# A change to a kernel

A Trainium2 kernel in raw Bass. Each change is traced through the code before it is run; then its result is given, and at the end why.

## The inputs

From the reference program:

~~~python
kernel_name = 'mk_gnn_preln_d2_gnn_r64_0b1a18'
~~~

The reference program's inputs, by name, type and shape:

~~~text
x: float32 [50000, 128]
src: int32 [12500]
dst: int32 [12500]
edge_attr_128: float32 [12500, 128]
edge_weight: float32 [12500]
L0_gnn_W_weight: float32 [128, 128]
L0_gnn_W_bias: float32 [128]
L1_gnn_W: float32 [4, 128, 128]
L1_gnn_We: float32 [4, 128, 128]
L1_gnn_att_src: float32 [4, 128]
L1_gnn_att_dst: float32 [4, 128]
L1_gnn_att_edge: float32 [4, 128]
L1_gnn_bias: float32 [4, 128]
L1_gnn_ln_gamma: float32 [4, 128]
L1_gnn_ln_beta: float32 [4, 128]
~~~

## The kernel

This version passes the check below. Parts that the changes do not touch are left out, as marked.

~~~python
import concourse.bass as bass
from concourse import mybir
from contextlib import ExitStack
F32 = mybir.dt.float32
I32 = mybir.dt.int32
BF16 = mybir.dt.bfloat16
ALU = mybir.AluOpType
ACT = mybir.ActivationFunctionType
AX = mybir.AxisListType
D = 128
N = 50000
E = 12500
L = 4
P = 125
C = E // P
Q = 4
# ... lines 17 to 24 stand in the diff
BIG = 1e30
NOWHERE = 1 << 23
SHARES = [8, 3, 3, 3, 3]
def gnn_kernel(nc, x, src, dst, ea, ew, w0, b0, wg, we, att_s, att_d, att_e, bg, gamma, beta, out):
    ctx = ExitStack()
    with ctx:
        ctx.enter_context(nc.allow_non_contiguous_dma(reason="a few hundred single elements, once"))
        def sb(name, shape, dt=F32):
            return ctx.enter_context(nc.sbuf_tensor(name, shape, dt))
        def sem(name):
            return ctx.enter_context(nc.semaphore(name))
        class Signal:
            def __init__(self, name):
                self.s, self.base = sem(name), 0
            def at(self, n):
                return self.s, self.base + n
        signals = {}
        def signal(*names):
            for n in names:
                if n not in signals:
                    signals[n] = Signal(n)
            got = [signals[n] for n in names]
            return got if len(got) > 1 else got[0]
        S = sb("S", [P, C, D])
        T = sb("T", [P, C, D])
        R = sb("R", [P, C + 1, D])
        X = R[:, 1:1 + 2 * DS * Q, :].rearrange("p (b r) f -> p b r f", b=2)
        YB = sb("Y", [D, DS, Q, D])
        Y = YB[0:P, :, :, :]
        XT = sb("XT", [D, NS, Q * P])
# ... lines 55 to 62 left out
        GC = sb("GC", [D, L])
        BC = sb("BC", [D, L])
        G3 = sb("G3", [P, D])
        B3 = sb("B3", [P, D])
# ... lines 67 to 76 left out
        keep, knext, rep, first, last, pen, penf, cont = (cols(n) for n in (
            "keep", "knext", "rep", "first", "last", "pen", "penf", "cont"))
        srcI, dstI, repI = (cols(n, I32) for n in ("srcI", "dstI", "repI"))
        wE, lg, ls, run, mx, tmp, alpha, aself, isq = (cols(n) for n in (
            "wE", "lg", "ls", "run", "mx", "tmp", "alpha", "aself", "isq"))
        AE = sb("AE", [P, C, L])
        AL = sb("AL", [P, C, L])
        INFO = sb("INFO", [P, C, 2])
        INFG = sb("INFG", [P, C, 2])
        SCS = sb("SCS", [P, C, 2])
        SCT = sb("SCT", [P, C, 2])
        st = sb("st", [P, 4, Q, 6])
        mv = sb("mv", [P, DS, Q, 2])
        rt = sb("rt", [P, DS, Q])
        nm = sb("nm", [P, DS, Q])
# ... lines 92 to 97 stand in the diff
        def tiles_of(bank):
            return bank[:, :].rearrange("p (a f) -> p a f", a=Q)
        PT, PZ = banks[0:4], [tiles_of(b) for b in banks[4:8]]
        DPT, DPZ = banks[0:3], [tiles_of(b) for b in banks[3:8]]
        info_t = nc.dram_tensor("info_t", [N, 2], F32, kind="Internal").ap()
        row_t = nc.dram_tensor("row_t", [E, D], F32, kind="Internal").ap()
# ... lines 104 to 111 stand in the diff
        class Chain:
            def __init__(self, dve, name, per=0):
                self.dve, self.done, self.per, self.n, self.base = dve, signal(name), per, 0, 0
            def turn(self, i):
                self.base, self.n = i * self.per, 0
            def add(self, ins):
                ins.then_inc(self.done.s, 1)
                self.n += 1
            def wait(self):
                self.dve.wait_ge(*self.done.at(self.base + self.n))
# ... lines 122 to 124 left out
            def end(self, total=None):
                self.done.base += self.base + self.n if total is None else total
# ... lines 127 to 131 left out
        def roots(v, s):
            return nc.scalar.activation(rt[:, s, :], v, ACT.Sqrt, bias=epsc[:, 0:1])
        def wide(v, n=Q):
            return v.unsqueeze(2).broadcast_to([P, n, D])
        def transposes(ps, tiles):
            for a, t in enumerate(tiles):
                ins = nc.tensor.transpose(ps[:, a * P:(a + 1) * P], t, ident[0:P, 0:P])
            return ins
        def products(pz, xt, w, bias):
# ... lines 141 to 148 left out
        def gather(pool, to, idx, table, rows, done):
            pool.indirect_dma_start(to, None, table, bass.IndirectOffsetOnAxis(ap=idx, axis=0),
                                    bounds_check=rows - 1, oob_is_err=False).then_inc(done, 16)
        def scatter(pool, table, idx, rows, frm, done):
            pool.indirect_dma_start(table, bass.IndirectOffsetOnAxis(ap=idx, axis=0), frm, None,
                                    bounds_check=rows - 1, oob_is_err=False).then_inc(done, 16)
# ... lines 155 to 189 left out
        with nc.Block() as block:
            @block.sync
            def _(sp):
                for a, b in ((WR, wg.rearrange("l k j -> k l j")), (WER, we.rearrange("l k j -> k l j")),
# ... lines 194 to 199 left out
                    sp.dma_start(a, b).then_inc(s_w, 16)
                dv = dst.rearrange("(p c) -> p c", p=P)
                sp.wait_ge(s_halo, 1)
                sp.dma_start(DH[:, 1:C + 1], dv).then_inc(s_meta, 16)
                sp.dma_start(DH[1:P, 0:1], dv[0:P - 1, C - 1:C]).then_inc(s_meta, 16)
                sp.dma_start(DH[0:P - 1, C + 1:C + 2], dv[1:P, 0:1]).then_inc(s_meta, 16)
                sp.dma_start(wE[:, :], ew.rearrange("(p c) -> p c", p=P)).then_inc(s_meta, 16)
                sp.dma_start(srcI[:, :], src.rearrange("(p c) -> p c", p=P)).then_inc(s_idx, 16)
                sp.dma_start(dstI[:, :], dv).then_inc(s_idx, 16)
                sp.wait_ge(s_bs, 1)
# ... lines 210 to 229 left out
            def _(pool):
# ... lines 231 to 240 left out
                nc.gpsimd.affine_select(out=MF[:, :], in_=MF[:, :], compare_op=ALU.is_gt, fill=0.0,
                                        base=0, pattern=[[1, P]], channel_multiplier=-1)
                nc.gpsimd.affine_select(out=MB[:, :], in_=MB[:, :], compare_op=ALU.is_gt, fill=0.0,
                                        base=0, pattern=[[-1, P]], channel_multiplier=1)
# ... lines 245 to 363 left out
        XSRC_EARLY = C // 2
        with nc.Block() as block:
# ... lines 366 to 370 left out
            def _(dve):
# ... lines 372 to 376 left out
                nc.vector.tensor_scalar(lg[:, :], run[:, :], 1.0, None, ALU.max).then_inc(s_degm, 1)
# ... lines 378 to 392 left out
            def _(pe):
# ... lines 394 to 396 left out
                def transpose(g):
                    if g >= 2:
                        pe.wait_ge(s_eac, g - 1)
                    transposes(PT[g % 2], [R[:, 1 + g * Q + a, :] for a in range(Q)]).then_inc(s_eaT, 1)
                transpose(0)
                for g in range(EG):
# ... lines 403 to 407 left out
                    for a in range(Q):
                        ins = nc.tensor.matmul(PZ[g % 2][0:P, 0, a * L:(a + 1) * L],
                                               XT[:, g % 2, a * P:(a + 1) * P], VE[:, :], start=True, stop=True)
# ... lines 411 to 414 left out
                                     stop=True).then_inc(seg.carried.s, 1)
            @block.scalar
            def _(act):
                act.wait_ge(s_degm, 1)
                nc.scalar.activation(ls[:, :], lg[:, :], ACT.Sqrt).then_inc(s_degr, 1)
                for g in range(EG):
                    act.wait_ge(s_eaT, g + 1)
                    if g >= 2:
# ... lines 423 to 647 stand in the diff
            def slot(t, u):
                for offset, op in (then if then and t >= HALF else ops):
                    if 0 <= t - offset < items:
                        op(t - offset, (u - offset) % NS)
            end = items + max(offset for offset, _ in ops)
            if unrolled:
                for t in range(end):
                    slot(t, t % NS)
                return
            head = -(-max(offset for offset, _ in ops) // NS) or 1
            for t in range(head * NS):
                slot(t, t % NS)
            parts = [(head, HALF // NS, ops), (HALF // NS, items // NS, then)] if then else [
                (head, items // NS, ops)]
            for first_turn, turns, part in parts:
# ... lines 663 to 686 left out
        class Norm:
# ... lines 688 to 696 left out
            def statistics(self, n, r):
                v = self.frm(n, r)
                take_wait(self.t + r % 2 * 2)
                for a in range(Q):
                    ins = nc.vector.bn_stats(self.st[:, r % 2, a, :], v[:, a, :])
                ins.then_inc(self.counted, 1)
            def aggregate(self, n, r):
                self.dve.wait_ge(self.counted, n + 1)
                take_wait(self.t + r % 2 * 2 + 1)
                for a in range(Q):
                    ins = nc.vector.bn_aggr(self.mv[:, r, a, :], self.st[:, r % 2, a, :])
                ins.then_inc(self.aggregated, 1)
            def root(self, act, n, r):
                act.wait_ge(self.aggregated, n + 1)
                nc.scalar.activation(self.rt[:, r, :], self.mv[:, r, :, 1], ACT.Sqrt,
                                     bias=epsc[:, 0:1]).then_inc(self.rooted, 1)
            def invert(self, n, r):
                self.dve.wait_ge(self.rooted, n + 1)
                nc.vector.reciprocal(self.rr[:, r, :], self.rt[:, r, :]).then_inc(self.inverted, 1)
            def scale(self, n, r):
                self.dve.wait_ge(self.inverted, n + 1)
                nc.vector.scalar_tensor_tensor(self.nm[:, r, :], self.mv[:, r, :, 0], -1.0, self.rr[:, r, :],
                                               ALU.mult, ALU.mult).then_inc(self.scaled, 1)
            def normal_scalar(self, act, n, r):
                act.wait_ge(self.scaled, n + 1)
                v, o = self.frm(n, r), self.to(n, r)
                for a in range(self.k):
                    ins = nc.scalar.activation(o[:, a, :], v[:, a, :], ACT.Identity,
                                               bias=self.nm[:, r, a:a + 1], scale=self.rr[:, r, a:a + 1])
# ... lines 726 to 734 left out
            def wait(self, eng, n):
                eng.wait_ge(self.by_scalar, n + 1)
                if self.k < Q:
                    eng.wait_ge(self.by_vector, n + 1)
        def carry_in(parts):
# ... lines 740 to 760 left out
            brought.base += 1
            copied.base += 1
            ended.base += parts - 1
        s_iscat = sem("info_scattered")
        s_igat = sem("info_gathered")
        def first_moves(pool, a, b):
            for m in range(a + XSRC_EARLY, b + XSRC_EARLY):
                step, c = divmod(m, C)
                if step == 0:
                    gather_x(pool, S, srcI, c, c + 1, s_xsrc)
                elif step == 1:
                    scatter(pool, info_t, repI[:, c:c + 1], N, INFO[:, c, :], s_iscat)
                elif step == 2:
                    gather_x(pool, T, dstI, c, c + 1, s_xdst)
                else:
# ... lines 776 to 782 stand in the diff
            sem("convS_" + n) for n in ("transposed", "xt_ready", "product_done", "message_ready",
                                        "bias_added", "slope_ready", "leaky_ready", "run_done", "x1_ready"))
        ln1 = Norm("convS_ln1", lambda n, r: group(S, n), lambda n, r: Y[:, r, :, :], 2, 0)
        ln2 = Norm("convS_ln2", lambda n, r: group(S, n), lambda n, r: group(S, n), 2, 1)
        def rows_free(eng, n):
            if not isinstance(n, int) or n >= NS:
                eng.wait_ge(x1_ready, n - (NS - 1))
        with nc.Block() as block:
            @block.tensor
            def _(pe):
                def transpose(n, r):
                    ln1.wait(pe, n)
                    transposes(PT[r], [Y[:, r, a, :] for a in range(Q)]).then_inc(t_done, 1)
                def product(n, r):
                    pe.wait_ge(xt_ready, n + 1)
                    products(PZ[r], XT[:, r, :], W0[:, :], None).then_inc(z_done, 1)
# ... lines 799 to 804 left out
            def _(act):
                act.wait_ge(s_alpha, 1)
                def copy_transposed(n, r):
                    act.wait_ge(t_done, n + 1)
                    nc.scalar.activation(XT[:, r, :], PT[r][:, 0:Q * P], ACT.Relu).then_inc(xt_ready, 1)
                def message(n, r):
                    act.wait_ge(z_done, n + 1)
                    for a in range(Q):
                        ins = nc.scalar.activation(column(R, n, a, 1), PZ[r][0:P, a, :], ACT.Copy,
                                                   scale=scalar_of(alpha, n, a))
                    ins.then_inc(m_ready, 1)
                def slope(n, r):
                    act.wait_ge(biased, n + 1)
                    nc.scalar.mul(Y[:, r, :, :], PZ[r][0:P, :, :], 0.01).then_inc(slope_ready, 1)
                def normalise_part(n, r):
                    rows_free(act, n)
                    ln1.normal_scalar(act, n, r)
# ... lines 822 to 826 left out
            def _(pool):
                def residual(n, r):
                    pool.wait_ge(leaky_ready, n + 1)
                    nc.gpsimd.tensor_tensor(group(S, n), group(S, n), Y[:, r, :, :], ALU.add).then_inc(x1_ready, 1)
                staggered(pool, G, [(0, residual)], unrolled=True)
            @block.vector
            def _(dve):
# ... lines 834 to 837 left out
                def run(a):
                    def step(n, r):
                        if a == 0:
                            dve.wait_ge(m_ready, n + 1)
                        if a or not isinstance(n, int) or n:
                            dve.wait_ge(run_done, n * Q + a)
                        run_on(n, a).then_inc(run_done, 1)
                    return step
                def normalise_part(n, r):
                    rows_free(dve, n)
                    ln1.normal_vector(n, r)
                def leak(n, r):
                    dve.wait_ge(slope_ready, n + 1)
# ... lines 851 to 859 left out
        carry_in(parts=1)
        t_done2, xt_ready2, z_done2, carried2, summed2, leaky_ready2, x1_ready2 = (
            sem("convT_" + n) for n in ("transposed", "xt_ready", "product_done", "carried_added", "sum_ready",
# ... lines 863 to 869 left out
        def rows_free2(eng, n):
            if not isinstance(n, int) or n >= NS:
                eng.wait_ge(x1_ready2, n - (NS - 1))
        with nc.Block() as block:
            @block.sync
            def _(sp):
                for i in range(STORES):
                    c0, c1 = i * STORE * Q, (i + 1) * STORE * Q
                    ln4.wait(sp, (i + 1) * STORE - 1)
                    dma2(sp, x1_v[:, c0:c1, :], R[:, c0 + 1:c1 + 1, :], s_x1)
                    dma2(sp, row_v[:, c0:c1, :], T[:, c0:c1, :], s_rows)
                sp.wait_ge(s_x1, 32 * STORES)
                sp.wait_ge(s_rows, 32 * STORES)
            @block.tensor
            def _(pe):
                def transpose(n, r):
                    ln3.wait(pe, n)
                    transposes(PT[r], [Y[:, r, a, :] for a in range(Q)]).then_inc(t_done2, 1)
                def product(n, r):
                    pe.wait_ge(xt_ready2, n + 1)
                    products(PZ[r], XT[:, r, :], W0[:, :], L).then_inc(z_done2, 1)
                staggered(pe, G, [(3, product), (2, transpose)])
            @block.scalar
            def _(act):
                def copy_transposed(n, r):
                    act.wait_ge(t_done2, n + 1)
                    nc.scalar.activation(XT[:, r, :], PT[r][:, 0:Q * P], ACT.Relu).then_inc(xt_ready2, 1)
                def normalise(n, r):
                    rows_free2(act, n)
                    ln3.normal_scalar(act, n, r)
# ... lines 900 to 931 left out
        s_refresh = sem("s_refreshed")
        def refresh(pool, a, b):
# ... lines 934 to 941 left out
        def attention(l):
            final = l == L - 1
            t_done, xt_ready, z_done, sq_ready, var_ready, rt_ready, copied, inverted, freed, scored = signal(
                "transposed", "xt_ready", "product_done", "squares_ready", "variance_ready", "root_ready",
                "message_copied", "root_inverted", "stream_freed", "scored")
            with nc.Block() as block:
                @block.tensor
                def _(pe):
                    def transpose(n, r):
                        buf, g = (S, T)[r % 2], n // 2
                        if n >= NS:
                            pe.wait_ge(*freed.at(n - NS + 1))
                        transposes(PT[r], [buf[:, g * Q + a, :] for a in range(Q)]).then_inc(t_done.s, 1)
                    def product(n, r):
                        pe.wait_ge(*xt_ready.at(n + 1))
                        if r % 2 == 0 and n >= NS:
                            pe.wait_ge(*copied.at(n - NS + 2))
                        products(PZ[r], XT[:, r, :], WC[:, l, :], l).then_inc(z_done.s, 1)
# ... lines 960 to 970 left out
                def _(act):
                    def copy_transposed(n, r):
                        act.wait_ge(*t_done.at(n + 1))
                        if l == 0:
                            ins = nc.scalar.activation(XT[:, r, :], PT[r][:, 0:Q * P], ACT.Relu)
                        else:
                            ins = nc.scalar.activation(XT[:, r, :], PT[r][:, 0:Q * P], ACT.Identity,
                                                       bias=BC[:, l - 1:l], scale=GC[:, l - 1:l])
                        ins.then_inc(xt_ready.s, 1)
# ... lines 980 to 987 left out
                    def root(n, r):
                        if r % 2 or final:
                            return
                        act.wait_ge(*var_ready.at(n + 2))
                        roots(ss[:, r, :], r).then_inc(rt_ready.s, 2)
                    staggered(act, 2 * G, [(3, root), (0, copy_transposed), (2, message)], unrolled=False)
                @block.vector
                def _(dve):
                    def measure(n, r):
# ... lines 997 to 1029 left out
                    def op(o, a, b, f):
                        ch.link(nc.vector.tensor_tensor(o[:, :], a, b, f))
# ... lines 1032 to 1070 left out
            with nc.Block() as block:
                @block.scalar
                def _(act):
                    def weigh(n, r):
                        for a in BOTH if not isinstance(n, int) or n < HALF else range(Q):
                            ins = nc.scalar.activation(column(R, n, a, 1), column(R, n, a, 1), ACT.Copy,
                                                       scale=scalar_of(alpha, n, a))
# ... lines 1078 to 1081 left out
                def _(dve):
# ... lines 1083 to 1095 left out
                    def run(n, r):
                        dve.wait_ge(*weighted.at(n + 1))
                        for a in range(Q):
                            step(n, a)
# ... lines 1100 to 1119 left out
            sum_ready, summed, rt_ready2, inverted2, scaled, t_ready = signal(
                "sum_ready", "sum_squares_summed", "root_ready", "root_inverted", "gamma_applied", "t_rows_final")
            with nc.Block() as block:
                @block.vector
                def _(dve):
                    def bring_in(carried):
                        def op(n, r):
                            for a in range(Q):
                                ins = nc.vector.scalar_tensor_tensor(
                                    column(T, n, a), carried[:, :], scalar_of(cont, n, a), column(T, n, a),
                                    ALU.mult, ALU.add)
                            ins.then_inc(sum_ready.s, 1)
                        return op
                    def rescale(n, r):
                        dve.wait_ge(*rt_ready2.at(n + 1))
                        nc.vector.reciprocal(rr[:, r, :], rt[:, r, :]).then_inc(inverted2.s, 1)
                        dve.wait_ge(*inverted2.at(n + 1))
                        tg = group(T, n)
                        if not final:
                            nc.vector.tensor_tensor(tg, tg, wide(rr[:, r, :]), ALU.mult).then_inc(t_ready.s, 1)
# ... lines 1140 to 1148 left out
                def _(act):
                    def square(n, r):
                        act.wait_ge(*sum_ready.at(n + 1))
                        for a in range(Q):
                            ins = nc.scalar.activation(Y[:, r, a, :], column(T, n, a), ACT.Square,
                                                       scale=D ** -0.5, accum_out=ss[:, r, a:a + 1])
                        ins.then_inc(summed.s, 1)
                    def root(n, r):
                        act.wait_ge(*summed.at(n + 1))
                        roots(ss[:, r, :], r).then_inc(rt_ready2.s, 1)
                    staggered(act, G, [(1, root), (0, square)])
                if final:
                    @block.gpsimd
                    def _(pool):
                        for c in range(C):
                            pool.wait_ge(*t_ready.at(c // Q + 1))
                            scatter(pool, out, repI[:, c:c + 1], N, T[:, c, :], s_out)
                        pool.wait_ge(s_out, 16 * C)
                else:
                    @block.sync
                    def _(sp):
                        for i in range(STORES):
                            c0, c1 = i * STORE * Q, (i + 1) * STORE * Q
                            sp.wait_ge(*t_ready.at((i + 1) * STORE))
                            dma2(sp, row_v[:, c0:c1, :], T[:, c0:c1, :], s_rows)
                        sp.wait_ge(s_rows, 32 * STORES * (l + 2))
            for sig in (sum_ready, summed, rt_ready2, inverted2, t_ready):
# ... lines 1176 to 1185 stand in the diff
def kernel(**inputs):
    import numpy as np
    import concourse.bacc as bacc
    from concourse.bass_utils import run_bass_kernel_spmd
    nc = bacc.Bacc("TRN2", target_bir_lowering=False, num_devices=1)
    arrays, args = {}, []
    for name in _INS:
        a = np.ascontiguousarray(inputs[name])
        arrays["in_" + name] = a
        args.append(nc.dram_tensor("in_" + name, a.shape, mybir.dt.from_np(a.dtype), kind="ExternalInput").ap())
    out = nc.dram_tensor("out_rows", (N, D), F32, kind="ExternalOutput").ap()
# ... lines 1197 to 1199 left out
~~~

## The check

Each version is built for the chip and then run in the instruction-level simulator with its race detector on. The run must end, and the outputs must be finite and agree with the reference within bounds. A version can fail by a data race, a semaphore race, a deadlock, NaN or inf, wrong values, a read of memory that it has not written, or a refusal by the build. The simulator fills memory that was never written with NaN and refuses most reads of bytes that still belong to an earlier tile.

## Change 1, to the kernel above

~~~diff
--- before.py
+++ after.py
@@ -17,8 +17,8 @@
 NS = 4
 HALF = C // Q // 2
 DS = 5
-ROUND = P * DS * Q
-ROUNDS = N // ROUND
+GROUPS = N // (P * Q)
+STEPS = 2 + L - 1
 SW = 64
 CORE = 112
 EPS = 1e-5
@@ -92,6 +92,10 @@
         epsc = sb("epsc", [P, 1])
         taken = sb("taken", [P, 8])
         rr = sb("rr", [P, DS, Q])
+        rtf = sb("rtf", [P, DS, Q])
+        rrf = sb("rrf", [P, DS, Q])
+        ssf = sb("ssf", [P, DS, Q])
+        FR = sb("FR", [P, 2, Q, D])
         ss = sb("ss", [P, DS, Q])
         car1 = sb("car1", [P, L])
         banks = [ctx.enter_context(nc.psum_tensor(f"bank{b}", [D, 512], F32)) for b in range(8)]
@@ -104,8 +108,8 @@
         x1_t = nc.dram_tensor("x1_t", [E, D], F32, kind="Internal").ap()
         row_v = row_t.rearrange("(p c) f -> p c f", p=P)
         x1_v = x1_t.rearrange("(p c) f -> p c f", p=P)
-        x_v = x.rearrange("(i p r) f -> i p r f", p=P, r=DS * Q)
-        out_v = out.rearrange("(i p r) f -> i p r f", p=P, r=DS * Q)
+        x_v = x.rearrange("(i p r) f -> i p r f", p=P, r=Q)
+        out_v = out.rearrange("(i p r) f -> i p r f", p=P, r=Q)
         def dma2(eng, dst_ap, src_ap, s):
             eng.dma_start(dst_ap[0:CORE], src_ap[0:CORE]).then_inc(s, 16)
             eng.dma_start(dst_ap[CORE:P], src_ap[CORE:P]).then_inc(s, 16)
@@ -423,225 +427,227 @@
                         act.wait_ge(s_aep, g - 1)
                     nc.scalar.activation(XT[:, g % 2, :], PT[g % 2][:, 0:Q * P], ACT.Copy).then_inc(s_eac, 1)
         segbox[0].end()
-        def dense(first_round, rounds, moves, move, arrive):
-            loaded = signal("x_loaded_0", "x_loaded_1")
-            stored = signal("out_stored_0", "out_stored_1")
-            (y_ready, y_part, scales_ready, beta_added, t_done, xt_ready, z_done, slope_ready, sq_ready,
-             var_ready, rt_ready, out_ready, summed, inverted, counted, leaked, joined, multiplied) = signal(
+        def in_rounds(groups):
+            return [(g, k) for r in range(0, groups, DS) for k in range(STEPS) for g in range(r, r + DS)]
+        def staircase(groups):
+            order = [None] * ((groups // DS * STEPS + DS - 1) * DS)
+            for g in range(groups):
+                for k in range(STEPS):
+                    order[((g // DS) * STEPS + k + g % DS) * DS + g % DS] = (g, k)
+            return order
+        def dense(first_group, groups, moves, move, arrive):
+            loaded = [[signal(f"x_loaded_{s}_{b}") for b in range(2)] for s in range(DS)]
+            stored = [[signal(f"out_stored_{s}_{b}") for b in range(2)] for s in range(DS)]
+            (y_ready, y_part, scales_ready, beta_added, t_done, xt_ready, z_done, leaked, sq_ready, var_ready,
+             rt_ready, inverted, counted, joined, summed, last_root, last_inverted, multiplied,
+             out_ready, sloped) = signal(
                 "rows_ready", "rows_ready_scalar", "scales_ready", "beta_added", "transposed", "xt_ready",
-                "product_done", "slope_ready", "squares_ready", "variance_ready", "root_ready", "out_ready",
-                "last_squares_summed", "root_inverted", "statistics_done", "leaky_done", "residual_added",
-                "gamma_multiplied")
-            STEPS = 2 + L - 1
-            K = STEPS * DS
-            ITEMS = K + DS
-            LN = 2 * DS
-            def slots(eng, ahead, behind, slot):
-                def turn(i, b):
-                    first, final = (isinstance(i, int) and i == 0), (isinstance(i, int) and i == rounds - 1)
-                    for n in range(-ahead if first else 0, ITEMS + (behind if final else 0)):
-                        def item(offset):
-                            m = n + offset
-                            if m < 0:
-                                return None if first else (i - 1, 1 - b, m + ITEMS)
-                            if m >= ITEMS:
-                                return None if final or m - ITEMS >= ITEMS else (i + 1, 1 - b, m - ITEMS)
-                            return i, b, m
-                        slot(item)
-                turn(0, 0)
-                if rounds > 3:
-                    with eng.Fori(0, (rounds - 2) // 2) as ii:
-                        turn(ii * 2 + 1, 1)
-                        turn(ii * 2 + 2, 0)
-                    rest = (rounds - 2) // 2 * 2 + 1
-                else:
-                    rest = 1
-                for i in range(rest, rounds):
-                    turn(i, i % 2)
+                "product_done", "leaky_done", "squares_ready", "variance_ready", "root_ready", "root_inverted",
+                "statistics_done", "residual_added", "last_squares_summed", "last_root_ready",
+                "last_root_inverted", "gamma_multiplied", "out_ready", "slope_ready")
+            order = in_rounds(groups)
+            visit = {q: v for q, v in enumerate(order) if v}
+            where = {v: q for q, v in visit.items()}
+            last = {where[g, STEPS - 1] + DS: g for g in range(groups)}
+            slots = range(-2, max(last) + 2)
+            def rank(positions):
+                return {q: n + 1 for n, q in enumerate(sorted(positions))}
+            nth = rank(visit)
+            nth_norm = rank(q for q, (g, k) in visit.items() if k < 2)
+            nth_first = rank(q for q, (g, k) in visit.items() if k == 0)
+            nth_join = rank(q for q, (g, k) in visit.items() if k == 1)
+            nth_square = rank(q for q, (g, k) in visit.items() if 0 < k < STEPS - 1)
+            nth_last = rank(last)
+            final = {g: nth_last[q] for q, g in last.items()}
+            def run(slot, ops):
+                for offset, op in ops:
+                    if slot + offset in visit:
+                        g, k = visit[slot + offset]
+                        op(slot + offset, g, k, g % DS)
+            def run_last(slot, ops):
+                for offset, op in ops:
+                    if slot + offset in last:
+                        g = last[slot + offset]
+                        op(slot + offset, g, g % DS)
+            def rows(g):
+                return X[:, g // DS % 2, g % DS * Q:(g % DS + 1) * Q, :]
             with nc.Block() as block:
                 @block.gpsimd
                 def _(pool):
-                    parts = rounds * DS
-                    for n in range(parts):
-                        i, s = divmod(n, DS)
-                        move(pool, moves * n // parts, moves * (n + 1) // parts)
-                        pool.wait_ge(*t_done.at(i * K + DS + s + 1))
-                        xs = X[:, i % 2, s * Q:(s + 1) * Q, :]
-                        nc.gpsimd.tensor_tensor(xs, xs, B3[:, :].unsqueeze(1).broadcast_to([P, Q, D]),
-                                                ALU.add).then_inc(beta_added.s, 1)
-                    for done, value in arrive:
-                        pool.wait_ge(done, value)
+                    done = 0
+                    added = 0
+                    for q in slots:
+                        upto = moves * max(q, 0) // (max(slots) - 8)
+                        upto = min(upto, moves)
+                        move(pool, done, upto)
+                        done = upto
+                        if q - 8 in visit and visit[q - 8][1] == 1:
+                            pool.wait_ge(*t_done.at(nth[q - 8]))
+                            xs = rows(visit[q - 8][0])
+                            nc.gpsimd.tensor_tensor(xs, xs, B3[:, :].unsqueeze(1).broadcast_to([P, Q, D]),
+                                                    ALU.add).then_inc(beta_added.s, 1)
+                    move(pool, done, moves)
+                    for at, value in arrive:
+                        pool.wait_ge(at, value)
                 @block.sync
                 def _(sp):
-                    for i in range(rounds + 2):
-                        if i >= 2:
-                            sp.wait_ge(*out_ready.at((i - 1) * DS))
-                            dma2(sp, out_v[first_round + i - 2], X[:, i % 2, :, :], stored[i % 2].s)
-                            sp.wait_ge(*stored[i % 2].at(32 * (i // 2)))
-                        if i < rounds:
-                            dma2(sp, X[:, i % 2, :, :], x_v[first_round + i], loaded[i % 2].s)
+                    for g in range(min(2 * DS, groups)):
+                        dma2(sp, rows(g), x_v[first_group + g], loaded[g % DS][g // DS % 2].s)
+                    before = None
+                    for q in sorted(last):
+                        g = last[q]
+                        sp.wait_ge(*out_ready.at(nth_last[q]))
+                        dma2(sp, out_v[first_group + g], rows(g), stored[g % DS][g // DS % 2].s)
+                        h, before = before, g
+                        if h is not None and h + 2 * DS < groups:
+                            sp.wait_ge(*stored[h % DS][h // DS % 2].at(32 * (h // (2 * DS) + 1)))
+                            dma2(sp, rows(h), x_v[first_group + h + 2 * DS], loaded[h % DS][h // DS % 2].s)
+                    for g in range(max(groups - 2 * DS, 0), groups):
+                        sp.wait_ge(*stored[g % DS][g // DS % 2].at(32 * (g // (2 * DS) + 1)))
                 @block.tensor
                 def _(pe):
-                    def product(i, b, n):
-                        if n >= K:
-                            return
-                        k, s = divmod(n, DS)
-                        pe.wait_ge(*xt_ready.at(i * K + (n + 1)))
+                    def product(q, g, k, s):
+                        pe.wait_ge(*xt_ready.at(nth[q]))
+                        if k == 0 and g >= DS:
+                            pe.wait_ge(*multiplied.at(final[g - DS]))
                         w, bias = (W0[:, :], L) if k == 0 else (WC[:, k - 1, :], k - 1)
-                        products(DPZ[s], XT[:, n % 4, :], w, bias).then_inc(z_done.s, 1)
-                    def transpose(i, b, n):
-                        if n >= K:
-                            return
-                        s = n % DS
-                        pe.wait_ge(*y_ready.at(i * K + (n + 1)))
-                        if n < LN:
-                            pe.wait_ge(*y_part.at(i * LN + (n + 1)))
-                        transposes(DPT[n % 3], [Y[:, s, a, :] for a in range(Q)]).then_inc(t_done.s, 1)
-                    def slot(item):
-                        for offset, op in ((-2, product), (0, transpose)):
-                            if item(offset):
-                                op(*item(offset))
-                    slots(pe, 0, 2, slot)
+                        products(DPZ[s], XT[:, q % 4, :], w, bias).then_inc(z_done.s, 1)
+                    def transpose(q, g, k, s):
+                        pe.wait_ge(*y_ready.at(nth[q]))
+                        if k < 2:
+                            pe.wait_ge(*y_part.at(nth_norm[q]))
+                        transposes(DPT[q % 3], [Y[:, s, a, :] for a in range(Q)]).then_inc(t_done.s, 1)
+                    for q in range(1, max(visit) + 4, 2):
+                        run(q, [(-3, product), (-2, product), (-1, transpose), (0, transpose)])
                 @block.scalar
                 def _(act):
-                    def root(i, b, n):
-                        k, s = divmod(n, DS)
-                        if k == STEPS:
-                            act.wait_ge(*summed.at(i * DS + (s + 1)))
-                        else:
-                            act.wait_ge(*var_ready.at(i * K + (n + 1)))
-                        roots(mv[:, s, :, 1] if k < 2 else ss[:, s, :], s).then_inc(rt_ready.s, 1)
-                    def copy_transposed(i, b, n):
-                        if n >= K:
-                            return
-                        k, s = divmod(n, DS)
-                        act.wait_ge(*t_done.at(i * K + (n + 1)))
-                        if k < 2:
-                            ins = nc.scalar.activation(XT[:, n % 4, :], DPT[n % 3][:, 0:Q * P], ACT.Relu)
-                        else:
-                            ins = nc.scalar.activation(XT[:, n % 4, :], DPT[n % 3][:, 0:Q * P], ACT.Identity,
-                                                       bias=BC[:, k - 2:k - 1], scale=GC[:, k - 2:k - 1])
-                        ins.then_inc(xt_ready.s, 1)
-                    def square(i, b, n):
-                        if n >= K:
-                            return
-                        k, s = divmod(n, DS)
-                        act.wait_ge(*z_done.at(i * K + (n + 1)))
+                    def square(q, g, k, s):
+                        act.wait_ge(*z_done.at(nth[q]))
                         if k == 0:
-                            nc.scalar.mul(Y[:, s, :, :], DPZ[s][0:P, :, :], 0.01).then_inc(slope_ready.s, 1)
+                            nc.scalar.mul(Y[:, s, :, :], DPZ[s][0:P, :, :], 0.01).then_inc(sloped.s, 1)
                         elif k == STEPS - 1:
                             for a in range(Q):
                                 ins = nc.scalar.activation(Y[:, s, a, :], DPZ[s][0:P, a, :], ACT.Square,
-                                                           scale=D ** -0.5, accum_out=ss[:, s, a:a + 1])
+                                                           scale=D ** -0.5, accum_out=ssf[:, s, a:a + 1])
                             ins.then_inc(summed.s, 1)
                         else:
                             nc.scalar.activation(Y[:, s, :, :], DPZ[s][0:P, :, :], ACT.Square,
                                                  scale=D ** -0.5).then_inc(sq_ready.s, 1)
-                    def normalise_part(i, b, n):
-                        if n >= LN:
+                    def root(q, g, k, s):
+                        act.wait_ge(*var_ready.at(nth[q]))
+                        roots(mv[:, s, :, 1] if k < 2 else ss[:, s, :], s).then_inc(rt_ready.s, 1)
+                    def root_last(q, g, s):
+                        act.wait_ge(*summed.at(nth_last[q]))
+                        nc.scalar.activation(rtf[:, s, :], ssf[:, s, :], ACT.Sqrt,
+                                             bias=epsc[:, 0:1]).then_inc(last_root.s, 1)
+                    def copy_transposed(q, g, k, s):
+                        act.wait_ge(*t_done.at(nth[q]))
+                        if k < 2:
+                            ins = nc.scalar.activation(XT[:, q % 4, :], DPT[q % 3][:, 0:Q * P], ACT.Relu)
+                        else:
+                            ins = nc.scalar.activation(XT[:, q % 4, :], DPT[q % 3][:, 0:Q * P], ACT.Identity,
+                                                       bias=BC[:, k - 2:k - 1], scale=GC[:, k - 2:k - 1])
+                        ins.then_inc(xt_ready.s, 1)
+                    def normalise_part(q, g, k, s):
+                        if k >= 2:
                             return
-                        k, s = divmod(n, DS)
-                        act.wait_ge(*scales_ready.at(i * LN + (n + 1)))
+                        act.wait_ge(*scales_ready.at(nth_norm[q]))
+                        if k == 0 and g >= DS:
+                            act.wait_ge(*last_root.at(final[g - DS]))
                         for a in range(ACT_TILES[k]):
-                            ins = nc.scalar.activation(Y[:, s, a, :], X[:, b, s * Q + a, :], ACT.Identity,
+                            ins = nc.scalar.activation(Y[:, s, a, :], rows(g)[:, a, :], ACT.Identity,
                                                        bias=nm[:, s, a:a + 1], scale=rr[:, s, a:a + 1])
                         ins.then_inc(y_part.s, 1)
-                    def slot(item):
-                        for offset, op in ((-3, square), (1, root), (-1, copy_transposed), (0, normalise_part)):
-                            if item(offset):
-                                op(*item(offset))
-                    slots(act, 1, 3, slot)
+                    for q in range(-2, max(last) + 2):
+                        run(q, [(-3, square), (1, root)])
+                        run_last(q, [(1, root_last)])
+                        run(q, [(-1, copy_transposed), (0, normalise_part)])
                 @block.vector
                 def _(dve):
-                    def rows(b, s):
-                        return X[:, b, s * Q:(s + 1) * Q, :]
-                    def statistics(b, n):
-                        s = n % DS
+                    def statistics(q, g):
                         take_wait(0)
                         for a in range(Q):
-                            ins = nc.vector.bn_stats(st[:, n % 2, a, :], rows(b, s)[:, a, :])
+                            ins = nc.vector.bn_stats(st[:, q % 2, a, :], rows(g)[:, a, :])
                         ins.then_inc(counted.s, 1)
-                    def begin(i, b, n):
-                        k, s = divmod(n, DS)
+                    def begin(q, g, k, s):
                         if k == 0:
-                            if s == 0:
-                                dve.wait_ge(*loaded[b].at((i - b) * 16 + 32))
-                            statistics(b, n)
+                            dve.wait_ge(*loaded[s][g // DS % 2].at(32 * (g // (2 * DS) + 1)))
+                            statistics(q, g)
                         elif k == 1:
-                            dve.wait_ge(*slope_ready.at(i * DS + (s + 1)))
+                            dve.wait_ge(*sloped.at(nth_first[where[g, 0]]))
                             nc.vector.tensor_tensor(Y[:, s, :, :], Y[:, s, :, :], DPZ[s][0:P, :, :],
                                                     ALU.max).then_inc(leaked.s, 1)
-                        elif k < STEPS:
-                            dve.wait_ge(*sq_ready.at(i * ((L - 1) * DS) + (n - LN + 1)))
+                        else:
+                            dve.wait_ge(*sq_ready.at(nth_square[where[g, k - 1]]))
                             nc.vector.tensor_reduce(ss[:, s, :], Y[:, s, :, :], AX.X,
                                                     ALU.add).then_inc(var_ready.s, 1)
-                    def join(i, b, n):
-                        k, s = divmod(n, DS)
+                    def join(q, g, k, s):
                         if k == 1:
-                            dve.wait_ge(*leaked.at(i * DS + (s + 1)))
-                            nc.vector.tensor_tensor(rows(b, s), rows(b, s), Y[:, s, :, :],
+                            dve.wait_ge(*leaked.at(nth_first[where[g, 0]]))
+                            nc.vector.tensor_tensor(rows(g), rows(g), Y[:, s, :, :],
                                                     ALU.add).then_inc(joined.s, 1)
-                    def measure(i, b, n):
-                        k, s = divmod(n, DS)
+                    def measure(q, g, k, s):
                         if k == 1:
-                            dve.wait_ge(*joined.at(i * DS + (s + 1)))
-                            statistics(b, n)
-                    def aggregate(i, b, n):
-                        if n < LN:
-                            dve.wait_ge(*counted.at(i * LN + (n + 1)))
+                            dve.wait_ge(*joined.at(nth_join[q]))
+                            statistics(q, g)
+                    def aggregate(q, g, k, s):
+                        if k < 2:
+                            dve.wait_ge(*counted.at(nth_norm[q]))
                             take_wait(1)
                             for a in range(Q):
-                                ins = nc.vector.bn_aggr(mv[:, n % DS, a, :], st[:, n % 2, a, :])
+                                ins = nc.vector.bn_aggr(mv[:, s, a, :], st[:, q % 2, a, :])
                             ins.then_inc(var_ready.s, 1)
-                    def invert(i, b, n):
-                        s = n % DS
-                        dve.wait_ge(*rt_ready.at(i * ITEMS + (n + 1)))
+                    def invert(q, g, k, s):
+                        dve.wait_ge(*rt_ready.at(nth[q]))
                         nc.vector.reciprocal(rr[:, s, :], rt[:, s, :]).then_inc(inverted.s, 1)
-                    def scale(i, b, n):
-                        s = n % DS
-                        if n < LN:
-                            dve.wait_ge(*inverted.at(i * ITEMS + (n + 1)))
+                    def scale(q, g, k, s):
+                        if k < 2:
+                            dve.wait_ge(*inverted.at(nth[q]))
                             nc.vector.scalar_tensor_tensor(nm[:, s, :], mv[:, s, :, 0], -1.0, rr[:, s, :], ALU.mult,
                                                            ALU.mult).then_inc(scales_ready.s, 1)
-                    def normalise(i, b, n):
-                        k, s = divmod(n, DS)
+                    def normalise(q, g, k, s):
                         if k < 2:
-                            dve.wait_ge(*scales_ready.at(i * LN + (n + 1)))
+                            dve.wait_ge(*scales_ready.at(nth_norm[q]))
                             for a in range(ACT_TILES[k], Q):
                                 ins = nc.vector.tensor_scalar(
-                                    Y[:, s, a, :], rows(b, s)[:, a, :], rr[:, s, a:a + 1], nm[:, s, a:a + 1],
+                                    Y[:, s, a, :], rows(g)[:, a, :], rr[:, s, a:a + 1], nm[:, s, a:a + 1],
                                     ALU.mult, ALU.add)
                             ins.then_inc(y_ready.s, 1)
                             return
-                        dve.wait_ge(*inverted.at(i * ITEMS + (n + 1)))
-                        if k < STEPS:
-                            nc.vector.tensor_tensor(Y[:, s, :, :], DPZ[s][0:P, :, :],
-                                                    wide(rr[:, s, :]), ALU.mult).then_inc(y_ready.s, 1)
-                            return
+                        dve.wait_ge(*inverted.at(nth[q]))
+                        nc.vector.tensor_tensor(Y[:, s, :, :], DPZ[s][0:P, :, :],
+                                                wide(rr[:, s, :]), ALU.mult).then_inc(y_ready.s, 1)
+                    def invert_last(q, g, s):
+                        dve.wait_ge(*last_root.at(nth_last[q]))
+                        nc.vector.reciprocal(rrf[:, s, :], rtf[:, s, :]).then_inc(last_inverted.s, 1)
+                    def multiply_last(q, g, s):
+                        dve.wait_ge(*last_inverted.at(nth_last[q]))
                         for a in range(Q):
                             ins = nc.vector.scalar_tensor_tensor(
-                                Y[:, s, a, :], DPZ[s][0:P, a, :], rr[:, s, a:a + 1], G3[:, :], ALU.mult, ALU.mult)
+                                FR[:, nth_last[q] % 2, a, :], DPZ[s][0:P, a, :], rrf[:, s, a:a + 1], G3[:, :],
+                                ALU.mult, ALU.mult)
                         ins.then_inc(multiplied.s, 1)
-                    def finish(i, b, n):
-                        k, s = divmod(n, DS)
-                        if k == STEPS:
-                            dve.wait_ge(*multiplied.at(i * DS + (s + 1)))
-                            dve.wait_ge(*beta_added.at(i * DS + (s + 1)))
-                            nc.vector.tensor_tensor(rows(b, s), rows(b, s), Y[:, s, :, :],
-                                                    ALU.add).then_inc(out_ready.s, 1)
-                    def slot(item):
-                        for offset, op in ((0, normalise), (-1, finish), (1, aggregate), (2, begin), (1, invert), (2, join), (1, scale), (2, measure)):
-                            if item(offset):
-                                op(*item(offset))
-                    slots(dve, 2, 1, slot)
-            for sig, each in ((y_ready, K), (t_done, K), (xt_ready, K), (z_done, K), (slope_ready, DS),
-                              (y_part, LN), (scales_ready, LN), (beta_added, DS), (summed, DS),
-                              (sq_ready, (L - 1) * DS), (var_ready, K), (rt_ready, ITEMS), (out_ready, DS),
-                              (inverted, ITEMS), (counted, LN), (leaked, DS), (joined, DS), (multiplied, DS)):
-                sig.base += each * rounds
-            for b in range(2):
-                loaded[b].base += 32 * ((rounds - b + 1) // 2)
-                stored[b].base += 32 * ((rounds - b + 1) // 2)
+                    def finish(q, g, s):
+                        dve.wait_ge(*multiplied.at(nth_last[q]))
+                        dve.wait_ge(*beta_added.at(nth_join[where[g, 1]]))
+                        nc.vector.tensor_tensor(rows(g), rows(g), FR[:, nth_last[q] % 2, :, :],
+                                                ALU.add).then_inc(out_ready.s, 1)
+                    for q in slots:
+                        run(q, [(0, normalise)])
+                        run_last(q, [(-1, finish), (0, multiply_last), (1, invert_last)])
+                        run(q, [(1, aggregate), (2, begin), (1, invert), (2, join), (1, scale), (2, measure)])
+            n = len(visit)
+            for sig, each in ((y_ready, n), (t_done, n), (xt_ready, n), (z_done, n), (leaked, groups),
+                              (y_part, 2 * groups), (scales_ready, 2 * groups), (beta_added, groups),
+                              (summed, groups), (sq_ready, (STEPS - 2) * groups), (var_ready, n), (rt_ready, n),
+                              (out_ready, groups), (inverted, n), (counted, 2 * groups), (joined, groups),
+                              (last_root, groups), (last_inverted, groups), (multiplied, groups), (sloped, groups)):
+                sig.base += each
+            for s in range(DS):
+                for b in range(2):
+                    uses = sum(1 for g in range(groups) if g % DS == s and g // DS % 2 == b)
+                    loaded[s][b].base += 32 * uses
+                    stored[s][b].base += 32 * uses
         G = C // Q
         BOTH = list(range(Q)) + list(range(HALF * Q, HALF * Q + Q))
         def staggered(eng, items, ops, unrolled=False, then=None):
@@ -776,7 +782,7 @@
                     if c == 0:
                         pool.wait_ge(s_iscat, 16 * C)
                     gather(pool, INFG[:, c, :], srcI[:, c:c + 1], info_t, N, s_igat)
-        dense(0, SHARES[0], 4 * C - XSRC_EARLY, first_moves,
+        dense(0, SHARES[0] * DS, 4 * C - XSRC_EARLY, first_moves,
               [(s_xsrc, 16 * C), (s_xdst, 16 * C), (s_igat, 16 * C)])
         s_alpha = sem("conv_alpha_ready")
         t_done, xt_ready, z_done, m_ready, biased, slope_ready, leaky_ready, run_done, x1_ready = (
@@ -1176,10 +1182,10 @@
                 sig.base += G
         done = SHARES[0]
         for l in range(L):
-            dense(done, SHARES[l + 1], C, refresh, [(s_refresh, 16 * C * (l + 1))])
+            dense(done * DS, SHARES[l + 1] * DS, C, refresh, [(s_refresh, 16 * C * (l + 1))])
             done += SHARES[l + 1]
             attention(l)
-        assert done == ROUNDS
+        assert done * DS == GROUPS
 _INS = ["x", "src", "dst", "edge_attr_128", "edge_weight", "L0_gnn_W_weight", "L0_gnn_W_bias", "L1_gnn_W",
         "L1_gnn_We", "L1_gnn_att_src", "L1_gnn_att_dst", "L1_gnn_att_edge", "L1_gnn_bias",
         "L1_gnn_ln_gamma", "L1_gnn_ln_beta"]
~~~

### Trace

1. The hunks in order, without judgement.
 - Constants: `ROUND`, `ROUNDS` give way to `GROUPS = N // (P * Q)` = 100 and `STEPS = 2 + L - 1` = 5.
 - SBUF: `rtf`, `rrf`, `ssf` of [125, 5, 4] and `FR` of [125, 2, 4, 128], all F32.
 - Views: `x_v`, `out_v` now use r=Q, one slab per group of 500 rows.
 - `dense`: rewritten around global positions `q`. Touches `X`, `Y`, `XT`, `DPT` (banks 0 to 2), `DPZ` (banks 3 to 7), `st`, `mv`, `rt`, `rr`, `nm`, `ss`. Load and store signals become 10 + 10; `last_root`, `last_inverted` are new. `sloped` takes the name "slope_ready".
 - Calls: `SHARES[..] * DS` groups, `done * DS`, and the final assert.

2. Sizes. 50000 = 100 × 500, and SHARES sum to 20, so 20 × 5 = 100 and the assert holds. The four tensors add 80 + 80 + 80 + 4096 = 4336 bytes per partition; the total cannot be formed because the other allocations are partly left out. `sqrt`, `reciprocal` and `scalar_tensor_tensor` on the new SBUF names use the engines of the old forms. `rtf` is written by `root_last` before `invert_last` reads it, `ssf` by `square` before `root_last`, and `FR` by `multiply_last` before `finish`.

3. Positions. `in_rounds(40)` yields q = 25·round + 5·k + s without gaps, so `visit` holds 0..999. `staircase` is defined but not called. `last = {where[g, STEPS - 1] + DS: g ...}` puts group 0 at 20 + 5 = 25, group 1 at 26, group 4 at 29, and group 39 at 1004. Position 25 is thus both the last norm of group 0 and the k = 0 visit of group 5, both in s = 0. The old schedule had 30 items a round; the tail now overlaps the next round's first step.

4. PE stream. For odd q it issues product(q-3), product(q-2), transpose(q-1), transpose(q). Does a transpose overwrite a bank still being copied? Transpose(q) uses bank q % 3, last held by q-3; product(q-3) in the same trip waited `xt_ready.at(nth[q])` for that position, so the copy has finished. Transpose(q-1) reuses q-4's bank, whose product came a trip earlier. `XT[:, q % 4]` is rewritten only after `t_done` of q, and product(q-4) precedes that transpose on PE; the Trainium skill's TensorE page says matmuls complete in program order. For 40 groups the last trip is q = 1001, with products 998 and 999. For 15 groups, trip 377 issues product 374. Closed.

5. Shared `DPZ[s]` and `Y[:, s]` at the overlap. Could product of (5, 0) overwrite bank 3 before group 0 is multiplied out? `pe.wait_ge(*multiplied.at(final[g - DS]))` asks for 1, which `multiply_last` of position 25 gives. Could normalise of position 25 write `Y` while the final `square` (position 20, scalar slot 23) still writes it? The scalar queue waits `last_root.at(final[g - DS])`; the vector queue ran `invert_last(25)` at slot 24, before `normalise(25)` at slot 25. That vector wait gives the memory ordering, and its place needs its own check.

6. Loads, stores and the pool. The first ten groups load into ten different (s, b) areas with ten signals, each reaching 32 from two DMAs; `begin` waits 32·(g // 10 + 1). A refill of h waits that h's store reached its 32-multiple. The pool adds `B3` only after `t_done` of the k = 1 visit, which follows both readers of the rows. No fault there.

7. First trips of the vector and scalar streams. Vector slot order: `normalise(q)`; then `finish(q-1)`, `multiply_last(q)`, `invert_last(q+1)`; then `aggregate(q+1)`, `begin(q+2)`, `invert(q+1)`, and the rest. Scalar slot order: `square(q-3)`, `root(q+1)`; then `root_last(q+1)`; then `copy_transposed(q-1)`, `normalise_part(q)`.
 - Slot -1: vector `aggregate(0)` raises `var_ready` to 1; scalar `root(0)` waits 1. Vector `invert(0)` then follows.
 - Slot 8: `aggregate(9)` raises `var_ready` to 10, then `begin(10)` (k = 2) raises it to 11 after `sq_ready` from square(5) at scalar slot 8. That square needs product(5), issued in PE trip 7. It proceeds.
 - Until slot 23 no position 1..24 is in `last`, so `run_last` does nothing.

8. Value of `var_ready` as slot 24 begins. It gets one increment per position: from `aggregate` when k < 2, from `begin` when k ≥ 2. `begin(24)` runs at vector slot 22 and makes 25. At slot 23 `aggregate(24)` does nothing (k = 4), and `begin(25)` is k = 0, so it only runs `statistics` and increments `counted`. The value stays 25.

9. Slot 24 on both queues. Can they pass one another?
 - Scalar: `square(21)`, then `root(25)`, because 25 is in `visit`. It executes `act.wait_ge(*var_ready.at(nth[q]))` with nth[25] = 26. `root_last(25)` comes after it in that queue.
 - Vector: `normalise(24)`, then `invert_last(25)`, because `last[25]` is group 0. It executes `dve.wait_ge(*last_root.at(nth_last[q]))` with value 1. `aggregate(25)`, the 26th increment of `var_ready`, stands in the following `run`.
 So `root(25)` needs `aggregate(25)`; that is behind `invert_last(25)`, which needs `last_root` ≥ 1; its only producer is `root_last(25)`, behind `root(25)`. Each queue holds the instruction the other waits for. The cycle closes.

10. Could another increment break it? `last_root` is raised only in `root_last`, first at position 25. `var_ready` within this call comes only from vector `aggregate` and `begin`, both behind the blocked wait. Signal bases cannot help, since both are 0 in this first `dense` call. The queues are in order: the Trainium skill's PSUM page calls the ScalarE and VectorE queues strict FIFO, and the waits stand in each engine's stream. A middle slot such as 49 repeats the pattern with position 50.

11. Is the tail alone safe? In the final round, positions 1000..1004 are not in `visit`, so `root` is skipped and the cycle does not arise. The first call has 40 groups and meets it at position 25 long before; the 15-group calls also have a second round.

12. Weighing. No data or semaphore race appeared in the lines before slot 24, and the build has no visible ground for refusal, although space and semaphore totals are partly unseen. The cycle in step 9 does not depend on timing: scalar stops at `var_ready` 26 with 25 present, vector stops at `last_root` 1 with 0 present, and PE, pool and sync then starve. The forecast is a hang in the first `dense` call, at the first overlap of a last norm with the next round.

Verdict before the run: it deadlocks (chance of passing: 3 in 100).

### Result

The version deadlocked.

~~~text
DeadlockException: Deadlock detected!
simulate(): machine quiescent with 56 timeline(s) still parked — deadlock:
  core 0 I-1072: parked on SemWait { wait: SyncWait { sync_type: semaphore, id: 155, ant_name: Some("transposed"), wait_mode: sem_ge_imm, wait_value: Some(31), wait_reg: None }, receive_overhead_ns: 35 }
  core 0 I-2017: parked on SemWait { wait: SyncWait { sync_type: semaphore, id: 169, ant_name: Some("out_ready"), wait_mode: sem_ge_imm, wait_value: Some(1), wait_reg: None }, receive_overhead_ns: 0 }
  core 0 I-2507: parked on SemWait { wait: SyncWait { sync_type: semaphore, id: 156, ant_name: Some("xt_ready"), wait_mode: sem_ge_imm, wait_value: Some(24), wait_reg: None }, receive_overhead_ns: 29 }
[cut]
~~~

## Trying a fix

Step 9 names this cycle. The cut message's `xt_ready` 24 is product(23), awaiting a copy behind root(25); `out_ready` 1 is the first store; `transposed` 31 is the pool at position 30. Putting `root_last` before `root` breaks it without moving the vector guard on `Y`.

~~~diff
--- before.py
+++ after.py
@@ -560,7 +560,7 @@
                         ins.then_inc(y_part.s, 1)
                     for q in range(-2, max(last) + 2):
-                        run(q, [(-3, square), (1, root)])
+                        run(q, [(-3, square)])
                         run_last(q, [(1, root_last)])
-                        run(q, [(-1, copy_transposed), (0, normalise_part)])
+                        run(q, [(1, root), (-1, copy_transposed), (0, normalise_part)])
                 @block.vector
                 def _(dve):
~~~

At scalar slot 24 `root_last(25)` needs only `summed` 1, given by square(20) at slot 23. It frees `invert_last(25)`, then `aggregate(25)`, then `root(25)`. Positions 26 to 29 and later rounds repeat this. No count or space changes. The first overlap was never executed, so a race over `FR`, `Y` or the refilled rows could still show; the printed waits appear to order them. Chance of passing: 85 in 100.

The patched version passed the check.

The pass confirms the cycle and its cure: the run gets past slot 24 and ends with accepted values, though the patched version was not run on a chip. The printed part of the message shows neither `var_ready` 26 nor `last_root` 1; those two waits follow from the code, and the patch changes only the order of `root` and `root_last` on the scalar queue. No part of the change is given up; `root` now follows `root_last`, whose `summed` wait is served from the scalar queue's own previous slot. Placing `invert_last` after `aggregate` in the same vector slot would, by the code, also break the cycle; no run tested it.

## Why change 1 failed

With in-order queues, no wait may stand ahead of an increment that the other queue needs before it can serve that wait. The old kernel kept to this with one item sequence: the last norm was item `k == STEPS`, served by the same `root` and `invert`. A chip would hang too (not run): the code fixes the order, and the Trainium skill's PSUM page makes both queues strict FIFO.

The trace in hindsight. The forecast of a hang was right; steps 8 and 9 decided it and hold.

False, without effect on the cause:
- Step 3, "`visit` holds 0..999": 40 groups times 5 steps give 0..199. "group 39 at 1004": it is 199 + 5 = 204.
- Step 4, "the last trip is q = 1001, with products 998 and 999": it is 201, with products 198 and 199. "trip 377 issues product 374": 15 groups give 75 positions, so trip 77 issues product 74.
- Step 11, "positions 1000..1004": they are 200..204.

The space and semaphore totals left open in steps 2 and 12 are settled for the build, since both versions reached simulation.

To carry over. When a change reorders waits and increments on queues that wait for each other, as by splitting one pipeline stage into an ordinary and a "last" variant that share a slot, write out the engines' issue orders at the first slot where the new order applies, and check that no wait stands ahead of an increment that another engine needs before it can serve that wait.
